# A change to a kernel

A Trainium2 kernel in raw Bass. Each change is traced through the code before it is run; then its result is given, and at the end why.

## The inputs

From the reference program:

~~~python
kernel_name = 'mk_prb_d2_jaxref_r8_b1c2cc'
~~~

The reference program's inputs, by name, type and shape:

~~~text
L0_attn_x: float32 [8, 256, 256]
L0_attn_W: float32 [256, 256]
L0_attn_lam_logit: float32 [4]
L0_attn_eta: float32 [4]
L0_attn_gamma: float32 [256]
L0_attn_beta: float32 [256]
L0_ffn_Wg: float32 [8, 256, 256]
L0_ffn_Wu: float32 [8, 256, 256]
L0_ffn_Wd: float32 [8, 256, 256]
L0_ffn_Ga: float32 [2, 256, 64]
L0_ffn_Gb: float32 [2, 64, 256]
L0_ffn_Ua: float32 [2, 256, 64]
L0_ffn_Ub: float32 [2, 64, 256]
L0_ffn_Da: float32 [2, 256, 64]
L0_ffn_Db: float32 [2, 64, 256]
L0_ffn_Wr: float32 [256, 8]
L0_ffn_temperature: float32 [1]
L1_attn_Wr: float32 [256, 256]
L1_attn_Wk: float32 [256, 256]
L1_attn_Wv: float32 [256, 256]
L1_attn_Wo: float32 [256, 256]
L1_attn_decay: float32 [256]
L1_attn_gn_weight: float32 [256]
L1_attn_gn_bias: float32 [256]
L1_ffn_gate_w: float32 [8, 256]
L1_ffn_expert_w: float32 [8, 256, 256]
L1_ffn_expert_b: float32 [8, 256]
~~~

## The kernel

This version passes the check below. Parts that the changes do not touch are left out, as marked.

~~~python
import math
from contextlib import ExitStack
import numpy as np
import concourse.bass as bass
from concourse import mybir
from concourse.alu_op_type import AluOpType as ALU
F32 = mybir.dt.float32
F32R = mybir.dt.float32r
I32 = mybir.dt.int32
U32 = mybir.dt.uint32
ACT = mybir.ActivationFunctionType
AX = mybir.AxisListType
P = 128
BATCH, TIME, D = 8, 256, 256
E = 8
RANK = 64
LORA = 6
KC = D // P
GB = 2
GT = GB * TIME
TILES = GT // P
GROUPS = BATCH // GB
LAST = GROUPS - 1
SCAN_AT = (5, 5, 5, 5)
NORM_AT = (4, 5, 5, 5)
REGION = LAST * GT
PIECES = 2 * LAST * GT // P + E - 1
SPARE = PIECES * P
UNITS = (PIECES + 1) // 2
UNIT_TILES = [range(2 * u, min(2 * u + 2, PIECES)) for u in range(UNITS)]
STAGES = 8
RINGS = 8
WIDE_UNITS = range(4, 9)
SCANS = 4
PAIRS = E // 2
JOBS = PAIRS * TILES
# ... lines 37 to 50 left out
WHERE = {name: n for n, name in enumerate(NAMES)}
MATS = len(NAMES)
WHOLE = slice(0, TILES)
LORA_NAMES = ("gate0", "up0", "gate1", "up1", "down0", "down1")
CHUNKS = ((0, 1), (1, 2), (2, 4), (4, 5), (5, 8), (8, 10), (10, 13), (13, 17), (17, 21), (21, 25), (25, 28),
          (28, 32), (32, 36), (36, 37))
CHUNK_OF = {n: c for c, (first, end) in enumerate(CHUNKS) for n in range(first, end)}
# ... lines 58 to 67 left out
        self.eng, self.sem, self.count = eng, sem, 0
# ... lines 69 to 72 left out
def build(nc, x, weights, lora_gu, lora_down, small, bias, gamma_row, beta_row, sorted_rows, returned, part, out):
    ctx = ExitStack()
    with ctx:
        def sb(name, shape, dt=F32):
            return ctx.enter_context(nc.sbuf_tensor(name, shape, dt))
        def sem(name):
            return ctx.enter_context(nc.semaphore(name))
# ... lines 80 to 103 left out
        rows = [sb(f"rows{n}", [P, TILES, D]) for n in range(2)]
        ln = sb("ln", [P, TILES, D])
        xT_hi = sb("xT_hi", [P, KC, GT], F32R)
        xT_lo = sb("xT_lo", [P, KC, GT], F32R)
        y_at = nc.sbuf_base
        sb("y_area", [P, 2, KC, GT])
        yT_hi = nc.alloc_sbuf_tensor_at("yT_hi", [P, KC, GT], F32R, offset=y_at)
        yT_lo = nc.alloc_sbuf_tensor_at("yT_lo", [P, KC, GT], F32R, offset=y_at + KC * GT * 4)
# ... lines 112 to 116 left out
        mid = sb("mid", [P, KC, GT])
        mid_hi = sb("mid_hi", [P, 2, KC, GT], F32R)
        mid_lo = sb("mid_lo", [P, 2, KC, GT], F32R)
        r_at = nc.sbuf_base
        r_half = sb("r_half", [P, GT])
        gatesT = nc.alloc_sbuf_tensor_at("gatesT", [BIAS_K, GT], F32R, offset=r_at)
# ... lines 123 to 131 left out
        base = sb("base", [P, E])
        row_gain = sb("row_gain", [P, TILES, 2])
        row_shift = sb("row_shift", [P, TILES, 2])
        def spent(name, cols):
            return w_raw[0:1, WHERE[name], cols]
        tile_id = spent("down2", slice(0, 32))
        passed = spent("down2", slice(32, 256)).rearrange("p (i e) -> p i e", e=E - 1)
        passed_tiles = spent("down2", slice(256, 480)).rearrange("p (i e) -> p i e", e=E - 1)
        filled = spent("down3", slice(0, E))
        ends = spent("down3", slice(E, 2 * E))
        ones = spent("down3", slice(2 * E, 3 * E))
        owner = spent("down3", slice(32, 64))
        start = spent("down3", slice(64, 96))
        owner_at = spent("down3", slice(128, 160)).bitcast(I32)
        rows_at = spent("down3", slice(160, 192)).bitcast(I32)
        to_row = w_raw[:, WHERE["down3"], 256:288].bitcast(U32)
        spare_row = w_raw[:, WHERE["down3"], 288:320]
        def over(label, tile_at, name, width, count=1):
            return nc.alloc_sbuf_tensor_at(label, [P, count * width], F32, offset=tile_at + WHERE[name] * KC * D * 4)
        PAIRS_AT = [(tile_at, first) for first in (2, 4) for tile_at in (w_hi_at, w_lo_at)]
        PAIRS_AT = [(tile_at, f"gate{first + n}") for tile_at, first in PAIRS_AT for n in range(2)]
        stage = [over(f"stage{n}", *PAIRS_AT[n], D + 1, 2)[:, :].rearrange("p (i d) -> p i d", i=2)
                 for n in range(STAGES)]
        pieceT_hi = [w_hi[:, WHERE[n], :, :].rearrange("p k (i s) -> p k i s", i=2) for n in ("down2", "down3")]
        pieceT_lo = [w_lo[:, WHERE[n], :, :].rearrange("p k (i s) -> p k i s", i=2) for n in ("down4", "down5")]
# ... lines 157 to 166 stand in the diff
        mv0 = sb("mv0", [P, TILES, 2])
        rstd0 = sb("rstd0", [P, TILES])
        shift0 = sb("shift0", [P, TILES])
        stats_h = sb("stats_h", [P, TILES, 6])
        mv_h = sb("mv_h", [P, TILES, 2])
        rstd_h = sb("rstd_h", [P, TILES])
        shift_h = sb("shift_h", [P, TILES])
        stats1 = sb("stats1", [P, TILES, 6])
        mv1 = sb("mv1", [P, TILES, 2])
        rstd1 = sb("rstd1", [P, TILES])
        stats_g = sb("stats_g", [P, GB, KC * 6])
        mv_g = sb("mv_g", [P, GB, 2])
        mean_g = sb("mean_g", [P, GB])
        spread_g = sb("spread_g", [P, GB])
        rstd_g = sb("rstd_g", [P, GB])
        gain_g = sb("gain_g", [P, KC, GB])
        shift_g = sb("shift_g", [P, KC, GB])
        newton = sb("newton", [P, 3, TILES])
        logit0 = sb("logit0", [P, TILES, E])
        th0 = sb("th0", [P, TILES, E])
        dist = sb("dist", [P, TILES, E])
        zone = sb("zone", [P, TILES, E])
        th_e = sb("th_e", [P, 2, TILES, E])
        den_e = sb("den_e", [P, 2, TILES, E])
        halves = den_e[:, :, :, :].rearrange("p a (u v) e -> p (a u) v e", v=2)
# ... lines 192 to 205 left out
        G0, U0, G1, U1, D0, D1, M0, M1 = [
            ctx.enter_context(nc.psum_tensor(n, [P, 512], F32))
            for n in ("G0", "U0", "G1", "U1", "D0", "D1", "M0", "M1")]
        GU = [G0, U0, G1, U1]
        DN = [D0, D1]
        MT = [M0, M1]
# ... lines 212 to 229 left out
        stored = sem("stored")
# ... lines 231 to 247 left out
        chain_back = sem("chain_back")
# ... lines 249 to 263 left out
        gu_ps = sem("gu_ps")
# ... lines 265 to 278 left out
        gates_ready = sem("gates_ready")
        gatesT_ps = sem("gatesT_ps")
        gatesT_ready = sem("gatesT_ready")
        rkv_ps = sem("rkv_ps")
        r_ready = sem("r_ready")
        att_out = sem("att_out")
        moments_ready = sem("moments_ready")
        moments_ps = sem("moments_ps")
        gain_ready = sem("gain_ready")
        normed = sem("normed")
        att_hi_ready = sem("att_hi_ready")
        att_lo_ready = sem("att_lo_ready")
        y_ps = sem("y_ps")
        y_added = sem("y_added")
        proj_ps = sem("proj_ps")
        result_ready = sem("result_ready")
        k_used = sem("k_used")
        v_used = sem("v_used")
        chosen_step = sem("chosen_step")
        rank_ps = sem("rank_ps")
        place_ready = sem("place_ready")
        slots_ready = sem("slots_ready")
        row_gain_ready = sem("row_gain_ready")
        weighted_ready = sem("weighted_ready")
        zero_made = sem("zero_made")
# ... lines 304 to 310 stand in the diff
        unit_T_ps = sem("unit_T_ps")
        unit_hi_ready = sem("unit_hi_ready")
        unit_lo_ready = sem("unit_lo_ready")
# ... lines 314 to 325 stand in the diff
            return tile[:, WHERE[name], k, cols]
        def load_x(eng, g, half):
            source = x[bass.ds(g * GT + half * 2 * P, 2 * P), :]
            eng.dma_start(rows[g % 2][:, 2 * half:2 * half + 2, :], source.rearrange("(t p) d -> p t d", p=P))\
                .then_inc(x_loaded[half], 16)
        def norm_source(g):
            return rows[g % 2] if g < 2 else ln
        def half_cols(h):
            return slice(h * TIME, (h + 1) * TIME)
        def per_batch(a):
            return a.rearrange("p (b t) -> p b t", b=GB)
        def att_of(g):
            return att if g < LAST else att_late
        def att_hi_of(g):
            return yT_hi if g < LAST else mid_hi[:, 1, :, :]
        def att_lo_of(g):
# ... lines 342 to 347 stand in the diff
            return (GU[2 + u % 2] if u in WIDE_UNITS else MT[u % 2]), DN[(u + 1) % 2]
        def logitT(layer):
            return weighted[1][0:2 * E, 2 * layer:2 * layer + 2, 0:D]
        def logit0_bank(g):
            return D0 if g else M0
        def logit1_bank(g):
            return D1 if g < LAST else U0
        def unit_loads(u):
            return 16 * sum(len(UNIT_TILES[n]) for n in range(u % STAGES, u + 1, STAGES))
        def stored_by(end, ring):
            return 16 * sum(len(UNIT_TILES[u]) for u in range(ring, end, RINGS))
        def halves_of(bank):
            return bank[:, :].rearrange("p (n d) -> p n d", n=2)
        block = ctx.enter_context(nc.Block())
        @block.sync
        def _(sp):
            def load_chunk(c):
                first, end = CHUNKS[c]
                sp.dma_start(w_raw[:, first:end, :], weights[:, first:end, :]).then_inc(chunk_loaded[c], 16)
            def load_gu(e):
                rows = slice(e * RANK, (e + 1) * RANK)
                sp.dma_start(gu_factors[rows, :, :], lora_gu[rows, :, :]).then_inc(lora_gu_loaded[e], 16)
            load_x(sp, 0, 0)
            for c in range(6):
                load_chunk(c)
            sp.dma_start(beta[:, :], beta_row[:, :].partition_broadcast(P)).then_inc(beta_loaded, 16)
            load_gu(0)
            load_chunk(6)
            load_gu(1)
            sp.dma_start(down_factors[:, :, :], lora_down[:, :, :]).then_inc(lora_down_loaded, 16)
            sp.wait_ge(bias_made, 1)
            for row in BIAS_ROWS:
                sp.dma_start(bias_raw[row:row + E, :], bias[:, :]).then_inc(bias_loaded, 16)
            for c in range(7, len(CHUNKS)):
                load_chunk(c)
            sp.wait_ge(xn_ready, 2)
            for half in range(2):
                load_x(sp, 1, half)
            sp.wait_ge(toep_made, 1)
            sp.dma_start(gamma[:, :], gamma_row[:, :].partition_broadcast(P)).then_inc(gamma_loaded, 16)
            sp.wait_ge(zero_made, 1)
# ... lines 389 to 405 stand in the diff
            _, at_row = nc.values_load_multi_w_load_instructions(
                rows_at[:, 0:PIECES], engines=[nc.sync.engine], min_val=0, max_val=E * REGION,
                skip_runtime_bounds_check_because="the table holds an expert's region and a block inside it")
            sp.wait_ge(scattered, at(LAST, 16 * 2 * TILES, 0))
            def load_unit(u):
                for i, n in enumerate(UNIT_TILES[u]):
                    sp.dma_start(stage[u % STAGES][:, i, :], sorted_rows[bass.ds(at_row[n], P), :])\
                        .then_inc(unit_loaded[u % STAGES], 16)
# ... lines 414 to 438 stand in the diff
            nc.gpsimd.iota(expert_id[:, :], pattern=[[1, E]], base=0, channel_multiplier=0,
                           allow_small_or_imprecise_dtypes=True).then_inc(const_made, 1)
            nc.gpsimd.memset(carry_gain[:, 0, :], 0.0).then_inc(const_made, 1)
            nc.gpsimd.memset(bias_raw[:, :], 0.0).then_inc(bias_made, 1)
            pool.wait_ge(const_made, 3)
            nc.gpsimd.affine_select(out=ident[:, :], in_=ident[:, :], compare_op=ALU.not_equal, fill=1.0,
                                    base=0, pattern=[[-1, P]], channel_multiplier=1).then_inc(const_made, 1)
            nc.gpsimd.affine_select(out=carry_gain[:, 0, :], in_=carry_gain[:, 0, :],
                                    compare_op=ALU.not_equal, fill=1.0, base=0, pattern=[[-1, TIME]],
                                    channel_multiplier=1).then_inc(const_made, 1)
            def add_beta(g):
                pool.wait_ge(xn_ready, at(g, 2, 2))
                pool.wait_ge(xn_act_ready, at(g, 2, 2))
                for half in range(2):
                    pool.wait_ge(x_loaded[half], at(g, 16, 16))
                for t in range(TILES):
                    last = nc.gpsimd.tensor_tensor(rows[g % 2][:, t, :], rows[g % 2][:, t, :], beta[:, :], ALU.add)
                last.then_inc(beta_added, 1)
            def split_low(first, end):
                for n in range(first, end):
                    pool.wait_ge(high_ready, n + 1)
                    flat = w_lo[:, n, :, :].rearrange("p k d -> p (k d)")
                    nc.gpsimd.tensor_tensor(flat, w_raw[:, n, :],
                                            w_hi[:, n, :, :].rearrange("p k d -> p (k d)").bitcast(F32),
                                            ALU.subtract).then_inc(pool_low_ready, 1)
# ... lines 464 to 473 left out
            for t in range(TILES):
                ins = nc.gpsimd.tensor_tensor(rows[0][:, t, :], rows[0][:, t, :], beta[:, :], ALU.add)
# ... lines 476 to 490 left out
            def scan_add(g):
# ... lines 492 to 496 left out
                for t in range(TILES):
# ... lines 498 to 500 left out
                    nc.gpsimd.tensor_tensor(rows[g % 2][:, t, :], rows[g % 2][:, t, :], scan_part[:, t, :], ALU.add)\
                        .then_inc(scan_added, 1)
            def att_low(g):
                for c in range(KC):
                    pool.wait_ge(att_hi_ready, at(g, KC, c + 1))
                    nc.gpsimd.tensor_tensor(per_batch(att_lo_of(g)[:, c, :]), att_of(g)[:, c, :, :],
                                            per_batch(att_hi_of(g)[:, c, :]).bitcast(F32), ALU.subtract)\
                        .then_inc(att_lo_ready, 1)
# ... lines 509 to 514 left out
                steps(nc.gpsimd.tensor_copy(chosen_ahead[:, 1, :], chosen[:, 0, :]))
                for t in range(1, TILES):
                    steps(nc.gpsimd.tensor_tensor(chosen_ahead[:, t + 1, :], chosen_ahead[:, t, :], chosen[:, t, :],
                                                  ALU.add))
            def number_tokens(g):
                pool.wait_ge(cleared, 16 * (E + 1))
                pool.wait_ge(scattered, at(g, 16 * 2 * TILES, 0))
                for j in range(2):
                    nc.gpsimd.iota(weighted[j][:, :, D], pattern=[[P, TILES]], base=SPARE + j * REGION + g * GT,
                                   channel_multiplier=1, allow_small_or_imprecise_dtypes=True)\
                        .then_inc(tokens_made, 1)
            def scatter(g):
                pool.wait_ge(slots_ready, g + 1)
                pool.wait_ge(tokens_made, 2 * (g + 1))
                for t in range(TILES):
                    for j in range(2):
                        pool.wait_ge(weighted_ready, at(g, 2 * TILES, 2 * t + j + 1))
                        q = g * TILES + t
                        nc.gpsimd.indirect_dma_start(sorted_rows[:, :],
                                                     bass.IndirectOffsetOnAxis(slots[:, q, j:j + 1], 0),
                                                     weighted[j][:, t, :], None).then_inc(scattered, 16)
            def return_rows(u):
                tiles = UNIT_TILES[u]
                pool.wait_ge(to_row_made, u + 1)
                pool.wait_ge(unit_evicted, u + 1)
# ... lines 540 to 559 stand in the diff
                    nc.gpsimd.iota(spare_row, pattern=[[P, 32]], base=0, channel_multiplier=1,
                                   allow_small_or_imprecise_dtypes=True).then_inc(ids_made, 1)
                scan_add(g)
                if 0 < g < LAST:
                    add_beta(g + 1)
                if g == 0:
                    add_beta(1)
                if g < LAST:
                    count_chosen(g)
                    number_tokens(g)
                    if g == LAST - 1:
                        pool.wait_ge(down_ps, at(LAST, 2 * E, 2))
                        nc.gpsimd.iota(tile_id, pattern=[[1, 32]], base=0, channel_multiplier=0,
                                       allow_small_or_imprecise_dtypes=True).then_inc(ids_made, 1)
                    scatter(g)
                    if g == 0:
                        split_low(WHERE["o"], FIRST_MATS)
                    att_low(g)
                    if g == 1:
# ... lines 579 to 591 stand in the diff
                n = WHERE[name]
                if n in VECTOR_LOW:
                    pe.wait_ge(vector_low_ready, VECTOR_LOW.index(n) + 1)
                else:
                    pe.wait_ge(pool_low_ready, POOL_LOW.index(n) + 1)
            def passes(out_ap, pairs, first=True, last=True):
                n = 0
                for a_hi, a_lo, b_hi, b_lo in pairs:
                    for a, b in ((a_hi, b_hi), (a_hi, b_lo), (a_lo, b_hi)):
                        ins = nc.tensor.matmul(out_ap, a, b, start=(first and n == 0),
                                               stop=(last and n == 3 * len(pairs) - 1))
                        n += 1
                return ins
            def lora(i):
                src, row = LORA_FACTORS[i]
                a, b = src[row:row + RANK, 2 * (i % 2), :], src[row:row + RANK, 2 * (i % 2) + 1, :]
                for k in range(KC):
                    ins = nc.tensor.matmul(LORA_PS[i][:, k * D:(k + 1) * D], a[:, k * P:(k + 1) * P], b,
                                           start=True, stop=True)
                ins.then_inc(lora_ps, 1)
            def transpose_x(g):
                for k in range(KC):
                    for t in range(TILES):
                        if k == 0:
                            if t < 2:
# ... lines 617 to 619 left out
                        ins = nc.tensor.transpose(MT[k][:, t * P:(t + 1) * P], ln[:, t, k * P:(k + 1) * P],
                                                  ident[:, :])
                    ins.then_inc(xT_ps, 1)
            def router_start(bank, layer, hi, lo, done):
                for n, (part, k) in enumerate([(part, k) for part in (hi, lo) for k in range(KC)]):
                    if layer and part is lo and k == 0:
                        pe.wait_ge(yT_lo_ready, done[1] * KC)
                    ins = nc.tensor.matmul(bank[0:2 * E, :], routers[:, layer, k, :, :].rearrange("p a e -> p (a e)"),
                                           part[:, k, :], start=n == 0, stop=n == 2 * KC - 1)
# ... lines 629 to 636 left out
            def scan_input(g):
                need("mix")
                for b in range(GB):
                    for half in range(2):
                        cols = slice((2 * b + half) * P, (2 * b + half + 1) * P)
                        ins = passes(MT[b][:, half * D:(half + 1) * D],
# ... lines 643 to 652 left out
            def first_gate_up():
                for up in range(2):
                    n = WHERE[NAMES[up]]
                    cols = slice(0, P)
# ... lines 657 to 667 left out
                    ins.then_inc(gu_ps, 1)
            def gate_up(g, e, chunks=range(KC), between=None):
                for q in [2 * c + up for c in chunks for up in range(2)]:
# ... lines 671 to 680 left out
                    passes(GU[q][:, :], [(w_at(w_hi, name, k, slice(c * P, (c + 1) * P)),
                                          w_at(w_lo, name, k, slice(c * P, (c + 1) * P)),
                                          xT_hi[:, k, :], xT_lo[:, k, :]) for k in range(KC)])\
                        .then_inc(gu_ps, 1)
            def down(g, e):
                need(f"down{ORDER[e]}")
                pe.wait_ge(mid_lo_ready, at(g, 2 * E, 2 * e + 2))
                for t in range(TILES):
# ... lines 689 to 692 left out
                    cols = slice(t * P, (t + 1) * P)
                    ins = passes(DN[t // 2][:, (t % 2) * D:(t % 2 + 1) * D],
# ... lines 695 to 698 left out
            def project_rkv_half(g, h):
                cols = half_cols(h)
                for name, bank in (("r", GU[2 * h]), ("k", GU[2 * h + 1]), ("v", DN[h])):
                    if name == "v":
                        pe.wait_ge(unit_evicted, WIDE_UNITS.stop - 1 + h)
                    for c in range(KC):
                        ins = passes(bank[:, half_cols(c)], [(w_at(w_hi, name, k, slice(c * P, (c + 1) * P)),
                                                              w_at(w_lo, name, k, slice(c * P, (c + 1) * P)),
# ... lines 707 to 709 left out
            def transpose_y(g):
                for t in range(TILES):
                    pe.wait_ge(yn_ready, at(g, TILES, t + 1))
                    for k in range(KC):
                        ins = nc.tensor.transpose(MT[k][:, t * P:(t + 1) * P], ln[:, t, k * P:(k + 1) * P],
# ... lines 715 to 752 left out
            def project_rkv(g, c, tiles=WHOLE):
                cols = slice(tiles.start * P, tiles.stop * P)
                for name, bank in (("r", GU[2 * c]), ("k", GU[2 * c + 1]), ("v", DN[c])):
# ... lines 756 to 761 left out
                    passes(bank[:, cols], [(w_at(w_hi, name, k, slice(c * P, (c + 1) * P)),
                                            w_at(w_lo, name, k, slice(c * P, (c + 1) * P)),
                                            yT_hi[:, k, cols], yT_lo[:, k, cols]) for k in range(KC)])\
                        .then_inc(rkv_ps, 1)
            def expert_pair(g, job):
                pair, t = job // TILES, job % TILES
                c = (job % 4) // 2
                if t == 0:
                    need(f"expert{2 * pair + 1}")
                bank = (GU + MT)[job % 6]
# ... lines 772 to 775 left out
                elif job > 5:
                    pe.wait_ge(y_added, job - 5)
                cols = slice(t * P, (t + 1) * P)
                first = WHERE[f"expert{2 * pair}"]
                passes(bank[:, :].rearrange("p (e d) -> p e d", e=2),
                       [(yT_hi[:, k, cols], yT_lo[:, k, cols],
                         w_hi[:, first:first + 2, k, :], w_lo[:, first:first + 2, k, :]) for k in range(KC)])\
                    .then_inc(y_ps, 1)
            def moments(g, step):
                pe.wait_ge(moments_ready, at(g, 2, step + 1))
                bank = late_banks(g)[1]
                src = mv_g[:, :, 0] if step == 0 else spread_g[:, :]
                nc.tensor.matmul(bank[:, 4 * step:4 * step + GB], mean_w, src, start=True, stop=True)\
                    .then_inc(moments_ps, 1)
            def transpose_gates(g):
                pe.wait_ge(gates_ready, at(g, 1, 1))
                if g < LAST:
                    pe.wait_ge(place_ready, g + 1)
                for t in range(TILES):
                    ins = nc.tensor.transpose(late_banks(g)[0][0:BIAS_K, t * P:(t + 1) * P], gates_wide[:, t, :],
                                              ident[:, :])
                ins.then_inc(gatesT_ps, 1)
            def project_o(g):
                need("o")
                pe.wait_ge(gain_ready, at(g, 1, 1))
                pe.wait_ge(gatesT_ready, at(g, 1, 1))
# ... lines 802 to 813 stand in the diff
            pe.wait_ge(const_made, 5)
            transpose_x(0)
            first_gate_up()
            gate_up(0, 0, [1])
            pe.wait_ge(routers_ready, 1)
            router_start(M0, 0, xT_hi, xT_lo, (logitT_ps[0], 1))
            def unit(u, owners):
                unit_transpose(u)
                if u:
                    unit_product(u - 1, owners)
            def load_owners(first, end):
                pe.wait_ge(table_ready, 1)
                _, some = nc.values_load_multi_w_load_instructions(
                    owner_at[:, first:end], engines=[nc.tensor.engine], min_val=WHERE["expert0"],
                    max_val=WHERE["expert0"] + E - 1,
                    skip_runtime_bounds_check_because="the table holds the number of one of the experts")
                return list(some)
            def group(g, nxt):
                owners = []
                for e in range(1, E):
                    gate_up(g, e, [0])
                    if g == 0 and e == 1:
                        router_end(M0, 0, 0)
                    if g == LAST and e == E - 1:
                        need(f"expert{E - 1}")
# ... lines 839 to 875 left out
                    if e == SCAN_AT[g]:
                        pe.wait_ge(lora_added, LORA)
                        if g:
                            pe.wait_ge(result_ready, at(g - 1, TILES, TILES))
# ... lines 880 to 903 left out
                else:
# ... lines 905 to 928 left out
                    for u in range(12, UNITS):
                        unit(u, owners)
                    unit_product(UNITS - 1, owners)
                    for job in range(JOBS):
                        expert_pair(g, job)
                        if job == 2:
                            pe.wait_ge(unit_evicted, UNITS)
# ... lines 936 to 941 left out
            for g in range(GROUPS):
                group(g, g + 1 if g < LAST else None)
        @block.scalar
        def _(act):
# ... lines 946 to 955 left out
            def x_high(g):
                for k in range(KC):
                    act.wait_ge(xT_ps, at(g, KC, k + 1))
                    copy(xT_hi[:, k, :], MT[k][:, :]).then_inc(xT_hi_ready, 1)
            def z_high(g):
                for b in range(GB):
                    act.wait_ge(z_ps, at(g, GB, b + 1))
                    copy(z_hi[:, :, b, :], halves_of(MT[b])).then_inc(z_hi_ready, 1)
            def silu(g, e, c, mid_used=True):
                act.wait_ge(gu_ps, at(g, 4 * E, 4 * e + 2 * c + 1))
# ... lines 966 to 985 left out
            def scan_norm(g):
                act.wait_ge(scan_stats_ready, at(g, 1, 1))
                for t in range(TILES):
                    nc.scalar.activation(scan_part[:, t, :], MT[t % 2][:, (t // 2) * D:(t // 2 + 1) * D],
# ... lines 990 to 1029 left out
            def weigh(g, tiles):
# ... lines 1031 to 1033 left out
                for t in tiles:
                    for j in range(2):
                        nc.scalar.activation(weighted[j][:, t, 0:D], rows[g % 2][:, t, :], ACT.Identity,
                                             scale=row_gain[:, t, j:j + 1], bias=row_shift[:, t, j:j + 1])\
                            .then_inc(weighted_ready, 1)
            def gates_out(g):
                act.wait_ge(gatesT_ps, at(g, 1, 1))
                copy(gatesT[:, :], late_banks(g)[0][0:BIAS_K, :]).then_inc(gatesT_ready, 1)
# ... lines 1042 to 1058 left out
            def unit_out(u):
                act.wait_ge(unit_ps, u + 1)
                if u >= RINGS:
                    act.wait_ge(made_stored[u % RINGS], stored_by(u, u % RINGS))
                n = len(UNIT_TILES[u])
                copy(made[u % RINGS][:, 0:n, :], unit_banks(u)[1][:, 0:n * D].rearrange("p (i d) -> p i d", i=n))\
# ... lines 1065 to 1069 left out
            def group(g, nxt):
# ... lines 1071 to 1106 left out
                def y_high():
                    for k in range(KC):
                        act.wait_ge(yT_ps, at(g, KC, k + 1))
                        copy(yT_hi[:, k, :], MT[k][:, :]).then_inc(yT_hi_ready, 1)
# ... lines 1111 to 1124 left out
                else:
# ... lines 1126 to 1138 left out
                    for u in range(12, UNITS):
                        unit(u)
                    unit_out(UNITS - 1)
# ... lines 1142 to 1146 left out
                    for t in range(TILES):
                        act.wait_ge(result_ready, at(g, TILES, t + 1))
                        act.dma_start(out[g * GT + t * P:g * GT + (t + 1) * P, :], rows[g % 2][:, t, :])\
                            .then_inc(stored, 16)
            for g in range(GROUPS):
                group(g, g + 1 if g < LAST else None)
        @block.vector
        def _(dve):
# ... lines 1155 to 1203 left out
            def x_low(g):
                for k in range(KC):
                    dve.wait_ge(xT_hi_ready, at(g, KC, k + 1))
                    low(xT_lo[:, k, :], MT[k][:, :], xT_hi[:, k, :]).then_inc(xT_lo_ready, 1)
            def z_low(g):
                for b in range(GB):
                    dve.wait_ge(z_hi_ready, at(g, GB, b + 1))
                    low(z_lo[:, :, b, :], halves_of(MT[b]), z_hi[:, :, b, :]).then_inc(z_lo_ready, 1)
            def scan_stats(g):
                dve.wait_ge(h_ps, at(g, 2, 2))
                norm_stats(scan, [MT[t % 2][:, (t // 2) * D:(t // 2 + 1) * D] for t in range(TILES)],
# ... lines 1215 to 1280 left out
            def mid_mul(g, e, chunks=range(KC)):
                for c in chunks:
                    dve.wait_ge(silu_ready, at(g, 2 * E, 2 * e + c + 1))
                    dve.wait_ge(gu_ps, at(g, 4 * E, 4 * e + 2 * c + 2))
# ... lines 1285 to 1290 left out
            def down_add(g, e, halves=range(2)):
                if e == (0 if g else FIRST_BETA):
                    dve.wait_ge(beta_added, at(g, 1, 1))
                for t in [2 * h + i for h in halves for i in range(2)]:
                    if t % 2 == 0:
                        dve.wait_ge(down_ps, at(g, 2 * E, 2 * e + t // 2 + 1))
                    ins = v.scalar_tensor_tensor(rows[g % 2][:, t, :], DN[t // 2][:, (t % 2) * D:(t % 2 + 1) * D],
                                                 weight0[:, t, ORDER[e]:ORDER[e] + 1], rows[g % 2][:, t, :],
# ... lines 1299 to 1301 left out
            def attention_half_start(g, h):
# ... lines 1303 to 1307 left out
                v.tensor_tensor(att_late[:, :, h, :], att_late[:, :, h, :],
                                DN[h][:, :].rearrange("p (c t) -> p c t", c=KC), ALU.mult).then_inc(v_used, 1)
# ... lines 1310 to 1323 left out
            def y_add(g, h):
# ... lines 1325 to 1327 left out
                for t in (2 * h, 2 * h + 1):
                    ins = v.bn_stats(stats1[:, t, :], rows[g % 2][:, t, :])
# ... lines 1330 to 1333 left out
            def y_out(g):
                for t in range(TILES):
                    v.tensor_scalar(ln[:, t, :], rows[g % 2][:, t, :], mv1[:, t, 0:1], rstd1[:, t:t + 1],
                                    ALU.subtract, ALU.mult).then_inc(yn_ready, 1)
            def y_low(g):
                for k in range(KC):
                    dve.wait_ge(yT_hi_ready, at(g, KC, k + 1))
                    low(yT_lo[:, k, :], MT[k][:, :], yT_hi[:, k, :]).then_inc(yT_lo_ready, 1)
# ... lines 1342 to 1373 left out
            def make_table():
# ... lines 1375 to 1378 left out
                setup(v.scalar_tensor_tensor(filled, only, -float(REGION), base[0:1, :], ALU.mult, ALU.add))
# ... lines 1380 to 1391 left out
                setup(v.scalar_tensor_tensor(start, owner, float(REGION), start, ALU.mult, ALU.add))
                setup(v.tensor_scalar(rows_at, start, float(E * REGION), None, ALU.min))
# ... lines 1394 to 1417 left out
            def attention_start(g, c):
# ... lines 1419 to 1424 left out
                v.tensor_tensor(att[:, c, :, :], att[:, c, :, :],
                                DN[c][:, :].rearrange("p (b t) -> p b t", b=GB), ALU.mult).then_inc(v_used, 1)
# ... lines 1427 to 1445 left out
            def moments_middle(g):
                dve.wait_ge(moments_ps, at(g, 2, 1))
                back(v.tensor_copy(mean_g[:, :], late_banks(g)[1][:, 0:GB]))
                back(v.tensor_tensor(spread_g[:, :], mv_g[:, :, 0], mean_g[:, :], ALU.subtract))
                back(v.tensor_tensor(spread_g[:, :], spread_g[:, :], spread_g[:, :], ALU.mult))
                v.tensor_tensor(spread_g[:, :], spread_g[:, :], mv_g[:, :, 1], ALU.add)\
                    .then_inc(moments_ready, 1)
            def moments_end(g):
                dve.wait_ge(moments_ps, at(g, 2, 2))
                rsqrt(back, rstd_g[:, :], late_banks(g)[1][:, 4:4 + GB], 4 * GN_EPS, GB)
                back(v.tensor_tensor(gain_g[:, :, :], norm_w.unsqueeze(2).broadcast_to([P, KC, GB]),
                                     rstd_g[:, :].unsqueeze(1).broadcast_to([P, KC, GB]), ALU.mult))
                back(v.tensor_tensor(shift_g[:, :, :], gain_g[:, :, :],
                                     mean_g[:, :].unsqueeze(1).broadcast_to([P, KC, GB]), ALU.mult))
                v.tensor_tensor(shift_g[:, :, :], norm_b.unsqueeze(2).broadcast_to([P, KC, GB]),
                                shift_g[:, :, :], ALU.subtract).then_inc(gain_ready, 1)
            def pair_add(g, job):
                pair, t = job // TILES, job % TILES
                dve.wait_ge(y_ps, job + 1)
                for i in range(2):
                    if i:
                        back(ins)
                    ins = v.scalar_tensor_tensor(rows[g % 2][:, t, :], (GU + MT)[job % 6][:, i * D:(i + 1) * D],
                                                 gates[:, t, 2 * pair + i:2 * pair + i + 1], rows[g % 2][:, t, :],
                                                 ALU.mult, ALU.add)
                ins.then_inc(y_added, 1)
            def result(g):
                if g < LAST:
                    dve.wait_ge(weighted_ready, at(g, 2 * TILES, 2 * TILES))
# ... lines 1475 to 1484 stand in the diff
                    dve.wait_ge(lam_tanh, 1)
                    dve.wait_ge(const_made, 5)
                    setup(v.tensor_scalar(lam[:, 0, :], lam[:, 0, :], 0.5, 0.5, ALU.mult, ALU.add))
                unit, run = carry_gain[:, 0, :], carry_gain[:, 1, :]
                for k in scans:
                    setup(v.tensor_tensor_scan(run, lam[:, 0, k:k + 1].broadcast_to([P, TIME]), unit, 0.0,
                                               ALU.mult, ALU.add))
                    setup(v.scalar_tensor_tensor(gamma[:, :], run, lam[:, 1, k:k + 1],
                                                 gamma[:, :] if k else unit, ALU.mult, ALU.add))
                if SCANS - 1 not in scans:
                    v.memset(carrier[:, :], 0.0).then_inc(powers_made, 1)
                else:
                    setup(v.tensor_copy(toep_hi[:, :], gamma[:, :]))
                    low(toep_lo[:, :], gamma[:, :], toep_hi[:, :]).then_inc(toep_made, 1)
            def make_carry_gain(c):
                if c == 0:
                    dve.wait_ge(toep_made, 1)
                    dve.wait_ge(decay_tanh, 1)
                    setup(v.tensor_scalar(decay, decay, 0.5, 0.5, ALU.mult, ALU.add))
                    setup(v.tensor_scalar(decay, decay, 1e-7, None, ALU.max))
                p = carry_gain[:, c, :]
                d = decay[:, c:c + 1].broadcast_to([P, TIME - 1])
                setup(v.memset(p[:, 0:1], 1.0))
                setup(v.tensor_tensor_scan(p[:, 1:TIME], d, d, 1.0, ALU.mult, ALU.min))
                setup(v.tensor_scalar(p, p, 1e10, 1.0, ALU.mult, ALU.min))
            def split_routers():
                dve.wait_ge(small_loaded, 16)
                setup(v.reciprocal(inv_temp[:, :], temp))
                hi, lo = [routers[:, :, :, part, :].rearrange("p n k e -> p (n k) e") for part in range(2)]
# ... lines 1514 to 1527 left out
            setup(v.tensor_scalar(base[:, :], expert_id[:, :], float(REGION), None, ALU.mult))
# ... lines 1529 to 1542 left out
            def group(g, nxt, first=False):
                for e in range(1, E):
                    late = g == LAST and e == E - 1
                    if not (first and e == 1):
# ... lines 1547 to 1549 left out
                        if first and e in (3, 4, 5):
                            add_lora(2 * e - 6)
                            add_lora(2 * e - 5)
                        if first and e == NORM_AT[g]:
# ... lines 1554 to 1573 left out
                    if first and e == 1:
# ... lines 1575 to 1581 left out
                    if first and e == 3:
# ... lines 1583 to 1595 left out
                    if e == NORM_AT[g] and nxt is not None:
                        x_norm(nxt, stats if first else x_stats(nxt))
                    if g == LAST and e == 4:
                        make_table()
                    if first and e in (5, 6):
# ... lines 1601 to 1617 left out
                else:
# ... lines 1619 to 1638 left out
                    for u in range(13, UNITS):
# ... lines 1640 to 1644 left out
                    for job in range(JOBS):
# ... lines 1646 to 1651 left out
            for g in range(GROUPS):
                group(g, g + 1 if g < LAST else None, first=g == 0)
def kernel(L0_attn_x, L0_attn_W, L0_attn_lam_logit, L0_attn_eta, L0_attn_gamma, L0_attn_beta, L0_ffn_Wg,
# ... lines 1655 to 1667 left out
    def factors(pairs):
        return np.stack([m for first, second in pairs for m in (a(first).T, a(second))], axis=1)
    lora_gu = np.concatenate([factors([(a(L0_ffn_Ga)[e], a(L0_ffn_Gb)[e]), (a(L0_ffn_Ua)[e], a(L0_ffn_Ub)[e])])
                              for e in range(2)], axis=0)
    lora_down = factors([(a(L0_ffn_Da)[e], a(L0_ffn_Db)[e]) for e in range(2)])
    router = np.stack([a(L0_ffn_Wr).reshape(KC, P, E), a(L1_ffn_gate_w).T.reshape(KC, P, E)]).transpose(2, 0, 1, 3)
    channel = np.stack([a(L1_attn_decay), a(L1_attn_gn_weight), a(L1_attn_gn_bias)]).reshape(3, KC, P)\
        .transpose(2, 0, 1)
    rows = np.concatenate([a(L0_attn_lam_logit).reshape(-1), a(L0_attn_eta).reshape(-1),
                           a(L0_ffn_temperature).reshape(-1)])
    small = np.concatenate([router.reshape(P, -1), np.broadcast_to(rows, (P, rows.size)), channel.reshape(P, -1)],
                           axis=1)
    arrays = {
        "x": a(L0_attn_x).reshape(BATCH * TIME, D),
        "weights": weights,
        "lora_gu": lora_gu,
        "lora_down": lora_down,
        "small": small,
        "bias": a(L1_ffn_expert_b),
        "gamma_row": a(L0_attn_gamma).reshape(1, D),
        "beta_row": a(L0_attn_beta).reshape(1, D),
    }
    arrays = {k: np.ascontiguousarray(v) for k, v in arrays.items()}
    nc = bacc.Bacc("TRN2", target_bir_lowering=False, num_devices=1, dynamic_dma_scratch_size=4096)
    args = [nc.dram_tensor(k, v.shape, mybir.dt.from_np(v.dtype), kind="ExternalInput").ap()
            for k, v in arrays.items()]
# ... lines 1694 to 1700 stand in the diff
~~~

## The check

Each version is built for the chip and then run in the instruction-level simulator with its race detector on. The run must end, and the outputs must be finite and agree with the reference within bounds. A version can fail by a data race, a semaphore race, a deadlock, NaN or inf, wrong values, a read of memory that it has not written, or a refusal by the build. The simulator fills memory that was never written with NaN and refuses most reads of bytes that still belong to an earlier tile. The race detector takes semaphore waits and drains, with what follows from them, as order. Queue order serves between TensorE's matmuls and transposes, except in the row-tile case below; on another engine it does not order a compute instruction's write after an earlier compute instruction's read, whatever the distance. It also counts as data races, when nothing orders them, two engines on one PSUM bank and 32-partition quadrant, reads included; two matmuls from different row tiles of one tiling mode into one bank and quadrant; and two Pool instructions in which different Q7 cores both read or both write the same 16 partitions, the cores being counted from each operand's start partition. A wait on an engine's compute instruction covers its earlier compute instructions. Most reads of SBUF or PSUM bytes last written under another tensor's name are refused, padding included.

## Change 1, to the kernel above

~~~diff
--- before.py
+++ after.py
@@ -157,10 +157,7 @@
         made = [over(f"made_{n}", w_hi_at, n, D, 2)[:, :].rearrange("p (i d) -> p i d", i=2)
                 for n in ("down4", "down5", "gate6", "up6", "down6", "gate7", "up7", "down7")]
         sums_of = [over(f"sums_{n}", w_lo_at, n, D, TILES)[:, :].rearrange("p (t d) -> p t d", t=TILES)
-                   for n in ("gate6", "gate7")]
-        sums_of.append(rows[(LAST - 1) % 2][:, :, :])
-        fetched = [[over(f"fetched{g}{j}", *PAIRS_AT[2 * g + j], D, TILES)[:, :].rearrange("p (t d) -> p t d", t=TILES)
-                    for j in range(2)] for g in range(LAST)]
+                   for n in ("gate6", "gate7", "gate0")]
         att = ln[:, :, :].rearrange("p (c b) t -> p c b t", c=KC)
         att_late = ln[:, :, :].rearrange("p (b c) t -> p c b t", c=KC)
         stats0 = sb("stats0", [P, TILES, 6])
@@ -304,7 +301,7 @@
         cleared = sem("cleared")
         scattered = sem("scattered")
         part_stored = sem("part_stored")
-        part_loaded = sem("part_loaded")
+        part_loaded = [sem(f"part_loaded{g}") for g in range(LAST)]
         ids_made = sem("ids_made")
         table_ready = sem("table_ready")
         unit_loaded = [sem(f"unit_loaded{n}") for n in range(STAGES)]
@@ -314,12 +311,10 @@
         unit_ps = sem("unit_ps")
         unit_evicted = sem("unit_evicted")
         made_stored = [sem(f"made_stored{n}") for n in range(RINGS)]
-        fetched_rows = [sem(f"fetched_rows{n}") for n in range(LAST)]
+        joined = [sem(f"joined{g}") for g in range(LAST)]
         tokens_made = sem("tokens_made")
         to_row_made = sem("to_row_made")
         norm_x_loaded = [sem(f"norm_x_loaded{h}") for h in range(2)]
-        first_added = sem("first_added")
-        summed = sem("summed")
         def at(g, per, n):
             return g * per + n
         def w_at(tile, name, k, cols=slice(0, D)):
@@ -342,6 +337,10 @@
             return yT_lo if g < LAST else mid_lo[:, 1, :, :]
         def late_banks(g):
             return MT if g < LAST else DN
+        def proj_at(g, t):
+            if g < LAST:
+                return MT[t // 2][:, (t % 2) * D:(t % 2 + 1) * D]
+            return (DN + MT)[t][:, 0:D]
         def unit_banks(u):
             if u < WIDE_UNITS.start:
                 return MT
@@ -389,17 +388,19 @@
             for e in range(E + 1):
                 empty = sorted_rows[e * REGION:min((e + 1) * REGION, E * REGION + P), :].rearrange("(n p) d -> p n d", p=P)
                 sp.dma_start(empty, weighted[0][:, 0:1, :].broadcast_to([P, empty.shape[1], D + 1])).then_inc(cleared, 16)
+            def store_part(g):
+                for t in range(TILES):
+                    sp.wait_ge(result_ready, at(g, TILES, t + 1))
+                    sp.dma_start(part[g * GT + t * P:g * GT + (t + 1) * P, :], rows[g % 2][:, t, :])\
+                        .then_inc(part_stored, 16)
+                sp.wait_ge(part_stored, at(g, 16 * TILES, 16 * TILES))
             for g in range(2):
                 sp.wait_ge(att_lo_ready, at(g, KC, KC))
                 for half in range(2):
                     source = x[(g + 2) * GT + half * 2 * P:(g + 2) * GT + (half + 1) * 2 * P, :]
                     sp.dma_start(ln[:, 2 * half:2 * half + 2, :], source.rearrange("(t p) d -> p t d", p=P))\
                         .then_inc(norm_x_loaded[half], 16)
-                for t in range(TILES):
-                    sp.wait_ge(result_ready, at(g, TILES, t + 1))
-                    sp.dma_start(part[g * GT + t * P:g * GT + (t + 1) * P, :], rows[g % 2][:, t, :])\
-                        .then_inc(part_stored, 16)
-                sp.wait_ge(part_stored, at(g, 16 * TILES, 16 * TILES))
+                store_part(g)
                 for half in range(2):
                     load_x(sp, g + 2, half)
             sp.wait_ge(table_ready, 1)
@@ -414,25 +415,24 @@
             for u in range(STAGES):
                 sp.wait_ge(gu_ps, at(LAST, 4 * E, 8 if u < STAGES // 2 else 16))
                 load_unit(u)
+            def load_part(g):
+                sp.dma_start(sums_of[g], part[g * GT:(g + 1) * GT, :].rearrange("(p t) d -> p t d", t=TILES))\
+                    .then_inc(part_loaded[g], 16)
             sp.wait_ge(gu_ps, at(LAST, 4 * E, 24))
-            for g in range(2):
-                sp.dma_start(sums_of[g], part[g * GT:(g + 1) * GT, :].rearrange("(t p) d -> p t d", p=P))\
-                    .then_inc(part_loaded, 16)
+            for g in range(LAST - 1):
+                load_part(g)
+            store_part(LAST - 1)
+            sp.wait_ge(gu_ps, at(LAST, 4 * E, 28))
+            load_part(LAST - 1)
             for u in range(STAGES, UNITS):
                 sp.wait_ge(unit_T_ps, u - STAGES + 1)
                 sp.wait_ge(to_row_made, u - STAGES + 1)
                 load_unit(u)
-            for n in range(RINGS):
-                sp.wait_ge(made_stored[n], stored_by(UNITS, n))
             for g in range(LAST):
-                for j in range(2):
-                    first = SPARE + j * REGION + g * GT
-                    source = returned[first:first + GT, :]
-                    sp.dma_start(fetched[g][j], source.rearrange("(t p) d -> p t d", p=P)).then_inc(fetched_rows[g], 16)
-            for n in range(LAST * TILES):
-                sp.wait_ge(summed, n // 2 + 1)
-                sp.dma_start(out[n * P:(n + 1) * P, :], sums_of[n // TILES][:, n % TILES, :]).then_inc(stored, 16)
-            sp.wait_ge(stored, 16 * TILES * GROUPS)
+                sp.wait_ge(joined[g], 16 * 2)
+                sp.dma_start(out[g * GT:(g + 1) * GT, :].rearrange("(p t) d -> p t d", t=TILES), sums_of[g])\
+                    .then_inc(stored, 16)
+            sp.wait_ge(stored, 16 * (LAST + TILES))
         @block.gpsimd
         def _(pool):
             nc.gpsimd.memset(ident[:, :], 0.0).then_inc(const_made, 1)
@@ -540,20 +540,10 @@
                 for i, n in enumerate(tiles):
                     nc.gpsimd.indirect_dma_start(returned[:, :], bass.IndirectOffsetOnAxis(to_row[:, n:n + 1], 0),
                                                  made[u % RINGS][:, i, :], None).then_inc(made_stored[u % RINGS], 16)
-            def add_first(n):
-                g, pair = n // 2, slice(2 * (n % 2), 2 * (n % 2) + 2)
-                pool.wait_ge(fetched_rows[g], 16 * 2)
-                nc.gpsimd.tensor_tensor(fetched[g][0][:, pair, :], fetched[g][0][:, pair, :], fetched[g][1][:, pair, :],
-                                        ALU.add).then_inc(first_added, 1)
-            def add_second(n):
-                g, pair = n // 2, slice(2 * (n % 2), 2 * (n % 2) + 2)
-                pool.wait_ge(first_added, n + 1)
-                if g < LAST - 1:
-                    pool.wait_ge(part_loaded, 16 * 2)
-                else:
-                    pool.wait_ge(result_ready, at(LAST - 1, TILES, TILES))
-                nc.gpsimd.tensor_tensor(sums_of[g][:, pair, :], sums_of[g][:, pair, :], fetched[g][0][:, pair, :],
-                                        ALU.add).then_inc(summed, 1)
+            def join(g, j):
+                first = SPARE + j * REGION + g * GT
+                nc.gpsimd.dma_start(sums_of[g], returned[first:first + GT, :].rearrange("(p t) d -> p t d", t=TILES),
+                                    accum_op=ALU.add).then_inc(joined[g], 16)
             for g in range(GROUPS):
                 if g == LAST:
                     pool.wait_ge(down_ps, at(LAST, 2 * E, 4))
@@ -579,13 +569,15 @@
                         split_low(FIRST_MATS, MATS)
             for u in range(UNITS):
                 return_rows(u)
-            for n in range(2 * LAST):
-                add_first(n)
-                if n == 1:
-                    att_low(LAST)
-                if n:
-                    add_second(n - 1)
-            add_second(2 * LAST - 1)
+            for n in range(RINGS):
+                pool.wait_ge(made_stored[n], stored_by(UNITS, n))
+            for g in range(LAST):
+                pool.wait_ge(part_loaded[g], 16)
+                join(g, 0)
+            att_low(LAST)
+            for g in range(LAST):
+                pool.wait_ge(joined[g], 16)
+                join(g, 1)
         @block.tensor
         def _(pe):
             def need(name):
@@ -802,12 +794,13 @@
                 pe.wait_ge(att_lo_ready, at(g, KC, KC))
                 for t in range(TILES):
                     cols = slice(t * P, (t + 1) * P)
-                    o = late_banks(g)[t // 2][:, (t % 2) * D:(t % 2 + 1) * D]
+                    o = proj_at(g, t)
+                    if g == LAST and t >= 2:
+                        pe.wait_ge(y_added, JOBS - 8 + t)
                     nc.tensor.matmul(o, gatesT[:, cols], bias_w[:, :], start=True, stop=False)
                     ins = passes(o, [(att_hi_of(g)[:, k, cols], att_lo_of(g)[:, k, cols], w_at(w_hi, "o", k),
                                       w_at(w_lo, "o", k)) for k in range(KC)], first=False)
-                    if t % 2:
-                        ins.then_inc(proj_ps, 1)
+                    ins.then_inc(proj_ps, 1)
             pe.wait_ge(warm_made, 1)
             for _ in range(WARMUPS):
                 nc.tensor.matmul(D1[:, :], xT_lo[:, 0, 0:P], xT_lo[:, 0, :], start=True, stop=True)
@@ -1475,10 +1468,9 @@
                 else:
                     dve.wait_ge(y_added, JOBS)
                 for t in range(TILES):
-                    if t % 2 == 0:
-                        dve.wait_ge(proj_ps, at(g, 2, t // 2 + 1))
-                    v.tensor_tensor(rows[g % 2][:, t, :], rows[g % 2][:, t, :],
-                                    late_banks(g)[t // 2][:, (t % 2) * D:(t % 2 + 1) * D], ALU.add)\
+                    if g == LAST or t % 2 == 0:
+                        dve.wait_ge(proj_ps, at(g, TILES, t + 1 if g == LAST else t + 2))
+                    v.tensor_tensor(rows[g % 2][:, t, :], rows[g % 2][:, t, :], proj_at(g, t), ALU.add)\
                         .then_inc(result_ready, 1)
             def make_scan_matrix(scans):
                 if 0 in scans:
@@ -1694,7 +1686,7 @@
     out = nc.dram_tensor("out", (BATCH * TIME, D), F32, kind="ExternalOutput").ap()
     sorted_rows = nc.dram_tensor("sorted_rows", (E * REGION + P, D + 1), F32).ap()
     returned = nc.dram_tensor("returned", (SPARE + 2 * REGION, D), F32).ap()
-    part = nc.dram_tensor("part", (2 * GT, D), F32).ap()
+    part = nc.dram_tensor("part", (REGION, D), F32).ap()
     build(nc, *args, sorted_rows, returned, part, out)
     r = run_bass_kernel_spmd(nc, [arrays], core_ids=[0])
     return r.results[0]["out"].reshape(BATCH, TIME, D)
~~~

### Trace

1. Hunks in order.
 - `sums_of`: third entry moves from `rows[0]` to an `over` view at `gate0` of `w_lo`; `fetched` goes.
 - `part_loaded` becomes one semaphore per group; `joined[g]` replaces `fetched_rows`; `first_added` and `summed` go.
 - `proj_at` is new: for LAST, four banks D0, D1, M0, M1, columns 0:256.
 - SP: `store_part(g)` is factored out; `load_part(g)`, `store_part(2)` and a wait at `gu_ps` 28 are added; output becomes three stores; the final `stored` count changes.
 - Pool: `add_first`/`add_second` become `join`, an accumulating DMA; the `made_stored` waits move here from SP.
 - PE `project_o`: output at `proj_at`, waits on `y_added` for t = 2, 3, and `proj_ps` raised every t.
 - DVE `result`: new `proj_ps` counts and `proj_at`.
 - `part` grows to REGION = 1536 rows.

2. New home of `sums_of[2]`. Is `gate0` of `w_lo` still needed by matmuls? Its width is 4*256 = 1024 floats, two matrices of 512. The load follows `sp.wait_ge(gu_ps, at(LAST, 4 * E, 28))`, which is seven experts' gate and up products of the last group. The earlier waits (8, 16, 24) release experts 2,3, then 4,5, then 6,7 in the same way, so 28 suits an order in which expert 0 is seventh and expert 1 last. ORDER and NAMES are left out, so this is consistent rather than shown. Stages take gates 2 to 5 and `made` lies in `w_hi`, so no printed view overlaps it. The bytes are written whole under the new name by `load_part` before the accumulate reads them.

3. `part`. Group 2 stores rows 1024..1535, and `part` has 1536. `store_part(2)` waits `result_ready` 9..12 and then `part_stored` at(2, 64, 64) = 192, the full total of twelve stores, before the load. Each load raises its own `part_loaded[g]`, so the Pool wait for 16 has one possible source.

4. Can SP block the kernel at `store_part(2)`? It needs `result_ready` = 12, and PE itself waits for that count in group 3 at e = 5 (`pe.wait_ge(result_ready, at(g - 1, TILES, TILES))`). Hence it arrives before the last group's units and does not depend on later SP loads. No cycle there.

5. Row mapping. Loading, joining and storing all use "(p t) d -> p t d": partition p, slot t is row 4p + t of the group. `returned` is addressed by token number, SPARE + j*1536 + g*512 + token, and `part` is stored in token order. All agree, so the regrouping does not permute rows.

6. `join`. Accumulating DMA is allowed only on SWDGE according to the Trainium skill's DMA page, and this one is issued on gpsimd. Both sides are fp32, with 4 KiB contiguous per partition. That page warns that accumulates on the same bytes lose additions unless separated by a semaphore wait. For each g: `part_loaded[g]` >= 16, then join 0; `joined[g]` >= 16, then join 1. Only join 0 can have raised `joined[g]` at that wait, so its 16 means completion. SP stores after 32. `returned` is read after all eight `made_stored` totals. This closes.

7. Final count: SP makes 3 stores and ACT makes 4, so 16*(3 + 4) = 112. It matches. Semaphore number: +2 for `part_loaded`, 0 for `joined`, -2 for the removed pair; no growth.

8. Does Pool's new order starve PE? `att_low(LAST)` follows return_rows, the `made_stored` waits and three `part_loaded` waits. Those hang on units and on `gu_ps` 28, all before `project_o` in PE's order. No cycle.

9. `proj_ps`. Each group raises it 4 times. For g = 0, DVE waits 2 at t = 0 and 4 at t = 2: both halves of M0 are complete before its read, likewise M1. For LAST it waits 13, 14, 15, 16, one bank each. DVE therefore reads a different bank from the one PE fills next. Printed counts agree; any further waiter would be in omitted lines.

10. Banks D0 and D1 for LAST, t = 0, 1. `transpose_gates` writes D0, read by ACT's `gates_out`; `gatesT_ready` is awaited. Moments sit in D1, read by DVE's `moments_end`; `gain_ready` is awaited. Closed.

11. Banks M0 and M1 for LAST, t = 2, 3. `bank = (GU + MT)[job % 6]` gives M0 to jobs 4 and 10 and M1 to jobs 5 and 11; JOBS = 4*4 = 16, so job 16 does not exist. `pair_add(g, job)` reads the bank in two instructions and the second carries `ins.then_inc(y_added, 1)`, so job n's reads are over when `y_added` = n + 1. M0 is thus free at 11, M1 at 12.

12. What does PE wait for? `pe.wait_ge(y_added, JOBS - 8 + t)`: t = 2 gives 10, t = 3 gives 11. Ten covers pair_add 0..9, not the reads of job 10 in M0; eleven covers 0..10, not job 11 in M1. Could the counter carry an offset? `expert_pair` reuses a bank under `pe.wait_ge(y_added, job - 5)`: job 6 needs 1, for job 0. The same rule continued to jobs 16 and 17 gives 11 and 12. So each new wait is one short, and the one for t = 2 equals job 15's own wait (15 - 5 = 10), adding nothing.

13. Does another wait cover it? The result's `dve.wait_ge(y_added, JOBS)` is on DVE and does not hold PE. PE also waits `gain_ready` and `att_lo_ready`. If DVE issued `moments_end`, or another link of that chain, after pair_add(11), the order would follow. DVE's lines 1646 to 1651 inside and after the job loop are left out, so the place is not shown. Nothing printed supplies the order; the new `y_added` wait is the only printed one aimed at these reads.

14. Effect if uncovered: PE's bias matmul with `start=True` writes M0[:, 0:256] on all partitions while DVE may still read M0 for job 10. The PSUM page of the Trainium skill says that a TensorE write and a VectorE read in one bank and quadrant at once collide, disjoint columns included. The check counts the unordered pair even if timing separates it. M1 with job 11 is the same.

15. Weighing. Addressing, accumulation order, counts and the SP and Pool chains hold on the printed lines. The one fault is the short `y_added` threshold, an unordered PSUM access between PE and DVE on M0, then M1. An unseen placement of `moments_end` late among the jobs could hide it. The forecast is a data race.

Verdict before the run: it fails with a data race (chance of passing: 30 in 100).

### Result

The version failed with a data race.

~~~text
PsumBankConflict: PSUM bank conflict (core 0): PE WRITE(M0) and the earlier DVE READ(M0) both use PSUM bank 6, partitions 0-31, and nothing orders them: the earlier instruction is DVE instruction #1044 and engine PE is only synchronized with DVE instructions through #1042.
Prior Instruction I-7275 : DVE TensorScalarPtr wait:S[chain_back]>=179 out=[dt.float32@rows1_set+512:[[1024, 128], [1, 256]]] in=[dt.float32@M0_set+256:[[512, 128], [1, 256]], dt.float32@small_in_set+21:[[47, 128], [1, 1]], dt.float32@rows1_set+512:[[1024, 128], [1, 256]]] op0=AluOpType.mult reverse0=False op1=AluOpType.add reverse1=False apply_transpose=False is_tensor_scalar_addr=False is_scalar_tensor_tensor=True is_tensor_tensor_scan=False negate_second_output=False  update:S[y_added]++1
Current Instruction I-4551 :  PE Matmult wait:S[y_added]>=10 out=[dt.float32@M0_set:[[512, 128], [1, 256]]] in=[dt.float32r@bias_w_set:[[256, 96], [1, 256]], dt.float32r@gatesT_55_set+256:[[512, 96], [1, 128]]] start_tensor_calc=True stop_tensor_calc=False tile_size=(128, 128) tile_position=(0, 0) 
~~~

## Trying a fix

Step 12 found this fault. The message's PE write of M0 waits `y_added` >= 10, the t = 2 value of `JOBS - 8 + t`; the DVE read at M0 columns 256 up is job 10's second one, which raises `y_added` to 11. M1 at t = 3 is likewise one short.

~~~diff
--- before.py
+++ after.py
@@ -797,5 +797,5 @@
                     o = proj_at(g, t)
                     if g == LAST and t >= 2:
-                        pe.wait_ge(y_added, JOBS - 8 + t)
+                        pe.wait_ge(y_added, JOBS - 7 + t)
                     nc.tensor.matmul(o, gatesT[:, cols], bias_w[:, :], start=True, stop=False)
                     ins = passes(o, [(att_hi_of(g)[:, k, cols], att_lo_of(g)[:, k, cols], w_at(w_hi, "o", k),
~~~

The waits become 11 and 12, so job 10's reads of M0 and job 11's reads of M1 are finished before the writes, and no later job uses either bank. `y_added` reaches 16 without `project_o`, so no deadlock follows. The remaining risk is a second fault that the first report hid, in the new partition mapping, the accumulating DMAs or the `gate0` bytes, whose last readers rest partly on left-out lines. Chance of passing: 82 in 100.

The patched version passed the check.

The run confirms that the race on M0 is gone and the check found no second fault behind it; the patched version was not run on a chip. The patch cures the fault: 11 and 12 are exactly the counts of the last readers of M0 and M1, so nothing of the change is given up and no needless order is added. The M1 half was not tested alone. No other printed place needs the same mend.

## Why change 1 failed

The deciding rule is in the message and in the Trainium skill's PSUM page: two engines on one bank and quadrant need ordering, disjoint columns included. Before the change the last group projected into D0 and D1 through `late_banks`, away from the expert jobs' banks, so no wait on those jobs' reads was needed. A real overlap on a chip raises a collision and spoils data; whether timing produces one was not run.

The trace in hindsight. Step 12 decided it and holds. The message settles step 13's doubt: no omitted wait, such as one through `gain_ready`, carries PE past #1042. Step 2 leaned on ORDER and NAMES, left out, and steps 8 and 10 on left-out PE and bank-use lines; the patched version keeps all that code, so the simulator check does not fault it. Step 14's M1 half is likely but no run reported it, and the patched version has it removed too.

To carry over. When a matmul output moves into PSUM banks that an earlier loop used, find each bank's last reader on another engine and check that the write is ordered after it, by a wait that reaches that reader's count (index plus one here) or by another chain of waits that follows that read.
